# A change to a kernel

A Trainium2 kernel in raw Bass. Each change is traced through the code before it is run; then its result is given, and at the end why.

## The inputs

From the reference program:

~~~python
kernel_name = 'mk_gnn_resnorm_d2_gnn_r8_f70c3b'
~~~

The reference program's inputs, by name, type and shape:

~~~text
x: float32 [1250, 512]
src: int32 [21250]
dst: int32 [21250]
node_vec1: float32 [1250, 1]
L0_gnn_W1: float32 [512, 1024]
L0_gnn_b1: float32 [1024]
L0_gnn_W2: float32 [1024, 512]
L0_gnn_b2: float32 [512]
L0_gnn_eps: float32 [1]
L1_gnn_f_w1: float32 [64, 16]
L1_gnn_f_b1: float32 [16]
L1_gnn_f_w2: float32 [16, 16]
L1_gnn_f_b2: float32 [16]
L1_gnn_s1_w: float32 [4, 16, 512]
L1_gnn_s1_b: float32 [4, 512]
L1_gnn_b1_w: float32 [4, 16, 512]
L1_gnn_b1_b: float32 [4, 512]
L1_gnn_wq: float32 [4, 512, 512]
L1_gnn_bq: float32 [4, 512]
L1_gnn_wk: float32 [4, 512, 512]
L1_gnn_bk: float32 [4, 512]
L1_gnn_wv: float32 [4, 512, 512]
L1_gnn_bv: float32 [4, 512]
L1_gnn_wo: float32 [4, 512, 512]
L1_gnn_bo: float32 [4, 512]
L1_gnn_s2_w: float32 [4, 16, 512]
L1_gnn_s2_b: float32 [4, 512]
L1_gnn_b2_w: float32 [4, 16, 512]
L1_gnn_b2_b: float32 [4, 512]
L1_gnn_m_w1: float32 [4, 512, 512]
L1_gnn_m_b1: float32 [4, 512]
L1_gnn_m_w2: float32 [4, 512, 512]
L1_gnn_m_b2: float32 [4, 512]
~~~

## The kernel

This version passes the check below. Parts that the changes do not touch are left out, as marked.

~~~python
from contextlib import ExitStack
import numpy as np
import concourse.bass as bass
from concourse import mybir
ALU = mybir.AluOpType
ACT = mybir.ActivationFunctionType
AX = mybir.AxisListType
F32 = mybir.dt.float32
F32R = mybir.dt.float32r
BF16 = mybir.dt.bfloat16
F16 = mybir.dt.float16
I32 = mybir.dt.int32
P = 128
N = 1250
D = 512
E = 21250
H1 = 1024
L = 4
H = 4
KD = D // P
NT = -(-N // P)
NP = NT * P
ET = 125
NE = E // ET
HOT = 4
NEP = 2 * NE + 4
NOTHING = -1e30
LOWEST = -1e29
EPS = 1e-5
BANK = 512
ROUND = 12582912.0
TWO_PI = (6.28125, 0.0019353071693331003, 1.0253131677018246e-11)
GROUPS = [(0, 512), (512, 512), (1024, N - 1024)]
TILES_OF = [range(0, 4), range(4, 8), range(8, NT)]
NG = NT // 2
UNITS = [(g, h, s) for g in range(NG) for h in range(H) for s in range(2)]
def rows(t):
    return min(P, N - t * P)
ON_SCALAR = ("XT", "H", "M1", "T", "K")
ON_VECTOR = ("NB", "C1", "C2", "Y", "WO", "FS", "FB", "T", "M2", "Q", "K", "V")
STEPS = ("W", "OS", "QP", "N0", "SIN", "EXP", "AV", "S0")
MASK_PLACE = (0, 1, 2, 3, 4, 0, 2, 3, 4, 0)
def after(jobs, job, step):
    n = jobs.index(job) + 1
    return jobs[:n] + [step] + jobs[n:]
def l0_jobs():
    jobs = [("XT", t, 0) for t in range(NT)]
    jobs += [("NB", m, g) for g in range(3) for m in range(KD)]
    jobs += [("H", m, g) for g in range(3) for m in range(H1 // P)]
    for job, step in ((("H", 0, 2), "C2"), (("H", 1, 1), "C1")):
        for g in (2, 1, 0):
            jobs = after(jobs, job, (step, g, 0))
    jobs = after(jobs, ("H", 7, 0), ("SIN", 0, 0))
    jobs = after(jobs, ("H", 3, 1), ("EXP", 0, 0))
    return jobs
def turned_and_dense(product, dense, weights):
    jobs = []
    for i in range(NT + 1):
        mine = [(product, i, 0)] if i < NT else []
        if product != "Y":
            jobs += mine
# ... lines 62 to 73 left out
    jobs += [(dense, m, g) for g in (1, 2) for m in range(KD)]
    return jobs
def wo_m1_jobs():
    jobs = after(turned_and_dense("WO", "M1", "M1"), ("WO", 0, 0), ("AV", 0, 0))
    jobs = [("OS", t, 0) for t in range(2)] + jobs
    for t in range(2, NT):
        jobs.insert(jobs.index(("WO", t - 2, 0)), ("OS", t, 0))
    return after(jobs, ("M1", 1, 1), ("W", "M2", 0))
def qkv_jobs(product):
    jobs = turned_and_dense(product, "Q", "Q")
    jobs = after(jobs, ("Q", 1, 1), ("W", "K", 0))
    jobs += [("K", m, g) for g in range(3) for m in range(KD)]
    jobs = after(jobs, ("K", KD - 1, 1), ("W", "V", 0))
    jobs += [("V", t, 0) for t in range(NT)]
    jobs = after(jobs, ("V", NT - 3, 0), ("S0", 0, 0))
    for gh in range(2):
        jobs = after(jobs, ("V", 2 + gh, 0), ("QP", gh, 0))
    return jobs
def m2_last_jobs():
    return [("M2", t, 0) for t in range(NT)]
class Counts:
    def __init__(self, jobs, before=None):
        self.jobs, self.products, self.before = jobs, [], before
        first = before.next_bank if before else 0
        self.made, self.act_out, self.dve_out, self.bank = {}, {}, {}, {}
        made, act, dve = before.end if before else (0, 0, 0)
        for kind, a, b in jobs:
            if kind in ON_SCALAR:
                act += 1
                self.act_out[kind, a, b] = act
            if kind in ON_VECTOR:
                dve += 1
                self.dve_out[kind, a, b] = dve
            if kind in ON_SCALAR or kind in ON_VECTOR:
                made += 1
                self.made[kind, a, b] = made
                self.bank[kind, a, b] = (first + len(self.products)) % 8
                self.products.append((kind, a, b))
        self.end = (made, act, dve)
        self.next_bank = (first + len(self.products)) % 8
    def eight_before(self, n):
        if n >= 8:
            return self.products[n - 8], self
        if self.before:
            return self.before.products[n - 8], self.before
        return None, self
class Now:
    def __init__(self, made, act, dve, block):
        self.made, self.act, self.dve, self.block = made, act, dve, block
def gnn_kernel(nc, x_in, src, dst, noise, W1, b1, W2, b2, eps0, f_w1, f_b1, f_w2, f_b2, s1_w, s1_b,
               b1_w, b1_b, wq, bq, wk, bk, wv, bv, wo, bo, s2_w, s2_b, b2_w, b2_b, m_w1, m_b1,
               m_w2, m_b2, out):
    l0 = Counts(l0_jobs())
    qkv0 = Counts(qkv_jobs("Y"), l0)
    wo_m1 = Counts(wo_m1_jobs())
    m2_qkv = Counts(qkv_jobs("M2"), wo_m1)
    m2_last = Counts(m2_last_jobs(), wo_m1)
    start, per = qkv0.end, m2_qkv.end
    for counted in (qkv0, m2_qkv):
        assert all(counted.bank["V", t, 0] > 2 for t in range(NT - 3, NT))
    U = len(UNITS)
    GH = NG * H
    def now(i, eng=None):
        values = [i * per[n] + start[n] for n in range(3)]
        if eng is not None:
            values = [eng.snap(value) for value in values]
        return Now(*values, i)
    def y_stats(t):
        return 2 * t
    def n0_stats(t):
        return 2 * t + 1
    zero_now = Now(0, 0, 0, -1)
    last = now(L - 1)
    W_IN_BLOCK = {"WO": 3, "M1": 4, "M2": 5, "Q": 6, "K": 7, "V": 8}
    def w_index(kind, block):
        return 6 * block + W_IN_BLOCK[kind]
    def w_parts(kind, block):
        return (6 + KD - 1) * block + W_IN_BLOCK[kind] + 1 + (KD - 1) * (W_IN_BLOCK[kind] >= W_IN_BLOCK["WO"])
    def w_place(kind):
        return (W_IN_BLOCK[kind] + 1) % 2
    def w_loads(kind, block):
        c = W_IN_BLOCK[kind]
        return 3 * block + ((c + 1) // 2 if c % 2 else c // 2 + 1)
    x_first = nc.dram_tensor("x_first", (NT * P, D), F32, kind="Internal").ap()
    mask_dram = nc.dram_tensor("mask_dram", (NT, P, NP), F32, kind="Internal").ap()
    with ExitStack() as ctx:
        def sb(name, shape, dt=F32):
            return ctx.enter_context(nc.sbuf_tensor(name, shape, dt))
        def sem(name):
            return ctx.enter_context(nc.semaphore(name))
        ident = sb("ident", [P, P])
        rep = sb("rep", [P, P])
        stat6 = sb("stat6", [P, NT, 6])
        mv = sb("mv", [P, NT, 2])
        rstd = sb("rstd", [P, NT])
        ve = sb("ve", [P, NT])
        half = sb("half", [P, 1])
        small = sb("small", [P, 2, 4])
        eps1 = sb("eps1", [P, 1])
        table = sb("table", [1, NT + 1], I32)
        col_bias = sb("col_bias", [P, 3, KD])
        l0_bias = sb("l0_bias", [P, H1 // P])
        f_bias = sb("f_bias", [16, 2])
        SLAB = [("x", 20480), ("cond", 5024), ("q", 20480), ("kh", 40960), ("v", 20480), ("yp", 40960), ("q_parts", 4096), ("s_first", 5120),
                ("w", 32768), ("y", 6144), ("film", 4096), ("film_raw", 4096), ("row_bias", 6144)]
        base = -(-nc.sbuf_base // 32) * 32
        sb("slab", [P, sum(n for _, n in SLAB) // 4 + 8])
        offset = {}
        for name, size in SLAB:
            offset[name] = base
            base += size
        def at(part, plus, name, shape, dt=F32):
            return nc.alloc_sbuf_tensor_at(name, shape, dt, offset=offset[part] + plus)
        x = at("x", 0, "x", [P, NT, D])
        cond = at("cond", 0, "cond", [96, N], F32R)
        q = at("q", 0, "q", [P, KD, N])
        kh = at("kh", 0, "kh", [P, 2, KD, NP], F32R)
        v = at("v", 0, "v", [P, NT, D])
        yT = at("yp", 0, "yT", [P, 2, KD, N], F32R)
        pT = at("yp", 0, "pT", [P, 2, NT + 1, 2 * P])
        masks = [at("y", 0, "mask_y", [P, NP]), at("w", 0, "mask_w", [P, NP])] + [
            at("yp", 22528 + 5120 * n, f"mask_{n}", [P, NP]) for n in range(3)]
        q_parts = at("q_parts", 0, "q_parts", [P, 2, 2, 2 * P], F32R)
        w = at("w", 0, "w", [P, 2, 2, KD, D], F32R)
        w_raw = at("w", 0, "w_raw", [P, 2, 2, KD, D])
        s = at("w", 16384, "s", [P, 2, NP])
        s_first = at("s_first", 0, "s_first", [P, NP])
        def s_of(u):
            return s[0:rows(u % 2 + 2 * UNITS[u][0]), u % 2, :] if u else s_first[:]
        y = at("y", 0, "y", [P, 3, D])
        film = at("film", 0, "film", [96, 2 * D], F32R)
        film_raw = at("film_raw", 0, "film_raw_t", [96, 2 * D])
        row_bias = at("row_bias", 0, "row_bias_t", [P, 3, D])
        relu_out = v[:, 0:2, :]
        counts = at("kh", 0, "counts", [P, NT, NP])
        phase = at("yp", 20480, "phase", [64, 2, N])
        xT = at("q", 0, "xT", [P, KD, N])
        x_high = at("w", 0, "x_high", [P, NT, D], F32R)
        x_low = at("x", 0, "x_low", [P, NT, D], F32R)
        mask_out = at("yp", 20480, "mask_out", [P, 2, NP])
        mask_log = at("yp", 30720, "mask_log", [P, 2, NP])
        hidden = at("kh", 0, "hidden", [P, H1 // P, N])
        w1_l0 = at("w", 20480, "w1_l0", [P, KD, H1])
        w2_l0 = at("w", 0, "w2_l0", [P, H1 // P, D])
        x1 = at("v", 0, "x1", [P, NT, D])
        iota_n = at("yp", 0, "iota_n", [P, NP], F16)
        hot = at("yp", 2560, "hot", [P, HOT, NP + P], BF16)
        idx_rows = at("yp", 14848, "idx_rows", [P, 4, ET], I32)
        idx_f = at("yp", 16896, "idx_f", [P, 4, ET])
        span = at("yp", 18944, "span", [P, 4, NT])
        tl = at("yp", 19200, "tl", [NT, 2, NE])
        tl_iota = at("yp", 20608, "tl_iota", [NT, NE])
        tl_i32 = at("yp", 21504, "tl_i32", [NT, NE], I32)
        parts = at("yp", 24896, "parts", [1, 3, NT])
        most = at("yp", 25024, "most", [1, 1])
        spans = at("yp", 24832, "spans", [P, 4])
        bounds = at("yp", 24576, "bounds", [NT, 4])
        edge_of = at("yp", 24640, "edge_of", [NT, 2])
        edge_of_i = at("yp", 24672, "edge_of_i", [NT, 2], I32)
        earlier = at("yp", 24704, "earlier", [NT, NT])
        rel = at("v", 0, "rel", [NT, 3, NE])
        emb = at("v", 0, "emb", [64, KD, N])
        edge = at("film", 0, "edge", [ET, 2, NEP])
        f_mats = at("q_parts", 0, "f_mats", [64, 32])
        ps = ctx.enter_context(nc.psum_tensor("ps", [P, 8, BANK], F32))
        ps_flat = ps[:].rearrange("p b c -> p (b c)")
        idx_in, x_in_s, small_in, noise_in = sem("idx_in"), sem("x_loaded"), sem("small_in"), sem("noise_in")
        w1_in, w2_in, b2_in = sem("w1_in"), sem("w2_in"), sem("b2_in")
        consts = sem("consts")
        idx_t, tiles_s = sem("idx_transposed"), sem("edge_tables")
        bounds_ready, bounds_turned = sem("bounds_ready"), sem("bounds_turned")
        dv = sem("dve_step")
        hot_ready, hot_used = sem("hot_ready"), sem("hot_used")
        counts_out = sem("counts_out")
        cond_dve, cond_act = sem("cond_dve"), sem("cond_act")
        made = sem("product_made")
        act_out, dve_out = sem("copied_by_scalar"), sem("copied_by_vector")
        stat_s, mv_ready, rstd_ready, ve_s, biased = (
            sem("stats_made"), sem("mean_var_ready"), sem("rstd_ready"), sem("ve"), sem("bias_added"))
        x_high_done, x_split, x_whole = sem("x_high"), sem("x_split"), sem("x_whole_again")
        l0_twice, l0_ready = sem("x_twice"), sem("l0_normed")
        mask_ln, mask_dve, mask_ready, mask_saved = sem("mask_ln"), sem("mask_dve"), sem("mask_ready"), [sem(f"mask_saved_{n}") for n in range(2)]
        mask_in = [sem(f"mask_in_{n}") for n in range(5)]
        padded, tails_clear = sem("padding_cleared"), sem("tails_clear")
        w_in = [sem("w_in_first"), sem("w_in_second")]
        w_high, w_ready = sem("w_high"), sem("w_ready")
        bqk_in, mb1_in, film_in = sem("bq_bk_in"), sem("m_b1_in"), sem("film_in")
        bv_in, bo_in, mb2_in = sem("bv_in"), sem("bo_in"), sem("m_b2_in")
        film_hi, film_ready = sem("film_high"), sem("film_ready")
        q_high, q_ready = sem("q_high"), sem("q_ready")
        o_high, o_ready = sem("o_high"), sem("o_ready")
        h_high, h_ready = sem("h_high"), sem("h_ready")
        scored, masked, negm_s, exp_done = sem("scored"), sem("masked"), sem("neg_max"), sem("exp_done")
        den_s, rep_ready = sem("denominator"), sem("reciprocal_spread")
        turned, pT_out, summed, head_out = sem("turned"), sem("weights_out"), sem("summed"), sem("head_out")
        x1_saved, x1_in, x1_late, added, y_out, out_s = sem("x1_saved"), sem("x1_in"), sem("x1_late"), sem("x1_added"), sem("y_out"), sem("out_written")
        passed = sem("passed_waits")
        block = ctx.enter_context(nc.Block())
        EXACT = 4096
        CONSTS = 11
        QUADS_AT, BEFORE_AT = 2 ** 8, 2 ** 14
        TILES_DONE = 13
        def edge_tiles(eng, j):
            packed = eng.value_load(table[0:1, bass.ds(j, 1)], min_val=0, max_val=2 ** 24 - 1)
            first = eng.snap(packed & (QUADS_AT - 1)).with_bounds(min_val=0, max_val=NE - 1)
            quads = eng.snap((packed >> 8) & (BEFORE_AT // QUADS_AT - 1)).with_bounds(min_val=1, max_val=NE // HOT + 1)
            before = eng.snap(packed >> 14).with_bounds(min_val=0, max_val=NT * (NE // HOT + 1))
            return first, quads, before
        @block.sync
        def _(sp):
            for a, ind in enumerate((src, dst)):
                r = ind.rearrange("(t e) -> t e", e=ET)
                sp.dma_start(idx_rows[:, 2 * a, :], r[0:P]).then_inc(idx_in, 16)
                sp.dma_start(idx_rows[0:NE - P, 2 * a + 1, :], r[P:NE]).then_inc(idx_in, 16)
            sp.dma_start(x[:, 0:NT - 1, :], x_in[0:(NT - 1) * P].rearrange("(t p) d -> p t d", p=P)).then_inc(x_in_s, 16)
            sp.dma_start(x[0:rows(NT - 1), NT - 1, :], x_in[(NT - 1) * P:N]).then_inc(x_in_s, 16)
# ... lines 290 to 295 left out
            sp.dma_start(w1_l0[:], W1.rearrange("(k p) n -> p k n", p=P)).then_inc(w1_in, 16)
            sp.dma_start(row_bias[:, 2, :], b2.rearrange("(o n) -> o n", o=1).broadcast_to([P, D])).then_inc(b2_in, 16)
            def load_col(n, b, i, s_):
                sp.dma_start(col_bias[:, n, :], b[i].rearrange("(m p) -> p m", p=P),
                             allow_slow_non_contiguous=True).then_inc(s_, 16)
            def load_row(n, b, i, s_):
                sp.dma_start(row_bias[:, n, :], b[bass.ds(i, 1)].broadcast_to([P, D])).then_inc(s_, 16)
            def load_film(i, sw, sb_, bw, bb):
                for c, (wt, bt) in enumerate(((sw, sb_), (bw, bb))):
                    for r in range(3):
                        sp.dma_start(film_raw[32 * r:32 * r + 16, c * D:(c + 1) * D], wt[i]).then_inc(film_in, 16)
                        sp.dma_start(film_raw[32 * r + 16:32 * r + 17, c * D:(c + 1) * D], bt[bass.ds(i, 1)]).then_inc(film_in, 16)
            def load_w(kind, wt, i):
                p = w_place(kind)
                sp.dma_start(w_raw[:, p, 1, :, :], wt[i].rearrange("(k p) n -> p k n", p=P)).then_inc(w_in[p], 16)
# ... lines 311 to 333 left out
            def load_mask(t):
                sp.dma_start(masks[MASK_PLACE[t]][:], mask_dram[t]).then_inc(mask_in[MASK_PLACE[t]], 16)
            def attention_loads(jl, c, i):
                sp.wait_ge(made, c.made + jl.made["Q", KD - 1, 2])
                load_w("V", wv, i)
                load_mask(0)
                sp.wait_ge(made, c.made + jl.made["K", KD - 1, 2])
                load_w("WO", wo, i)
                load_mask(1)
            attention_loads(qkv0, zero_now, 0)
            def block_loads(c, more):
# ... lines 345 to 348 left out
                for t in range(2, NT):
                    if t >= 5:
                        old = max(n for n in range(t) if MASK_PLACE[n] == MASK_PLACE[t])
                        sp.wait_ge(masked, i * U + UNITS.index((old // 2, H - 1, old % 2)) + 1)
                    load_mask(t)
                sp.wait_ge(turned, i * U + U)
                load_w("M1", m_w1, i)
                if more:
# ... lines 357 to 379 left out
            for t in (*range(2, NT), 0, 1):
                if t == 2:
                    sp.wait_ge(summed, L * GH)
                elif t == 0:
                    sp.wait_ge(h_ready, L * 3 * KD)
                sp.dma_start(x1[0:rows(t), t, :], x_first[t * P:t * P + rows(t)]).then_inc(x1_in if t >= 2 else x1_late, 16)
            for t in range(NT):
                sp.wait_ge(y_out, t + 1)
# ... lines 388 to 390 left out
        def _(pool):
            nc.gpsimd.memset(ident[:], 0.0).then_inc(consts, 1)
            nc.gpsimd.memset(half[:], -0.5).then_inc(consts, 1)
            nc.gpsimd.memset(edge[:, 0, :], -1.0).then_inc(consts, 1)
            nc.gpsimd.memset(edge[:, 1, :], -1.0).then_inc(consts, 1)
            pool.wait_ge(consts, 4)
            nc.gpsimd.affine_select(out=ident[:], in_=ident[:], compare_op=ALU.not_equal, fill=1.0, base=0,
                                    pattern=[[-1, P]], channel_multiplier=1).then_inc(consts, 1)
            nc.gpsimd.iota(iota_n[:], [[1, NP]], base=0, channel_multiplier=0,
                           allow_small_or_imprecise_dtypes=True).then_inc(consts, 1)
            nc.gpsimd.iota(tl_i32[:], [[1, NE]], base=0, channel_multiplier=0).then_inc(consts, 1)
# ... lines 402 to 404 left out
            nc.gpsimd.affine_select(out=earlier[:], in_=earlier[:], compare_op=ALU.is_gt, fill=0.0, base=0,
                                    pattern=[[1, NT]], channel_multiplier=-1).then_inc(consts, 1)
            nc.gpsimd.iota(rep[0:32, 0:1].bitcast(I32), [[0, 1]], base=1, channel_multiplier=1).then_inc(consts, 1)
            def rstd_of(t, n):
                R = rows(t)
                pool.wait_ge(mv_ready, n + 1)
                pool.sem_inc(passed)
                nc.gpsimd.tensor_scalar(ve[0:R, t:t + 1], mv[0:R, t, 1:2], EPS, None, ALU.add).then_inc(ve_s, 1)
                pool.wait_ge(ve_s, n + 1)
                nc.gpsimd.tensor_tensor(rstd[0:R, t:t + 1], ve[0:R, t:t + 1], half[0:R, :], ALU.pow).then_inc(rstd_ready, 1)
            def split_film(n):
                pool.wait_ge(film_in, (n + 1) * 12 * 16)
                pool.sem_inc(passed)
                nc.gpsimd.tensor_copy(film[:], film_raw[:]).then_inc(film_hi, 1)
                pool.wait_ge(film_hi, n + 1)
                nc.gpsimd.tensor_tensor(film[64:96, :], film_raw[64:96, :], film[64:96, :].bitcast(F32),
                                        ALU.subtract).then_inc(film_ready, 1)
                pool.wait_ge(film_ready, n + 1)
            nc.gpsimd.memset(film_raw[:], 0.0).then_inc(padded, 1)
            pool.wait_ge(padded, 1)
            nc.gpsimd.affine_select(out=film_raw[0:32, 0:D], in_=film_raw[0:32, 0:D], compare_op=ALU.not_equal, fill=1.0,
                                    base=-17, pattern=[[0, D]], channel_multiplier=1).then_inc(padded, 1)
            pool.wait_ge(made, l0.made["XT", NT - 1, 0])
# ... lines 428 to 438 left out
            for t in range(NT):
# ... lines 440 to 443 left out
                pool.wait_ge(l0_twice, 2 * t + 1)
                nc.gpsimd.tensor_tensor(xt, xt, row_bias[0:rows(t), 2, :], ALU.add).then_inc(l0_twice, 1)
            split_film(0)
            for t in range(NT):
                rstd_of(t, y_stats(t))
                rstd_of(t, n0_stats(t))
            def add_bias(t, jl, c, row):
                R = rows(t)
                pool.wait_ge(dve_out, c.dve + jl.dve_out["FS", t, 0])
                nc.gpsimd.tensor_tensor(x[0:R, t, :], x[0:R, t, :], row_bias[0:R, row, :], ALU.add).then_inc(biased, 1)
            pool.wait_ge(x1_saved, 16 * NT)
            pool.wait_ge(bo_in, 16)
            for t in range(NT):
                add_bias(t, qkv0, zero_now, 1)
            def split_head_outputs(t, i):
                tile = slice(t * P, t * P + rows(t))
                pool.wait_ge(o_high, i * NT + t + 1)
                nc.gpsimd.tensor_tensor(kh[:, 1, :, tile], q[:, :, tile], kh[:, 0, :, tile].bitcast(F32),
                                        ALU.subtract).then_inc(o_ready, 1)
# ... lines 463 to 488 left out
            for t in (*range(2, NT), 0, 1):
                R = rows(t)
# ... lines 491 to 499 left out
        def _(act):
            for t in range(NT):
                R = rows(t)
# ... lines 503 to 509 left out
            with act.Fori(0, NT // 2) as jj:
                for place in range(2):
# ... lines 512 to 514 left out
                    nc.scalar.copy(counts[:, :, bass.ds(j * P, P)],
                                   ps_flat[:, BANK * 3 * place:BANK * 3 * place + NP].rearrange("p (i d) -> p i d", d=P)
                                   ).then_inc(counts_out, 1)
            for t in range(NT):
# ... lines 519 to 536 left out
            def q_part(gh, i, queries_out=None):
                g, h = gh // H, gh % H
                wd = rows(2 * g) + rows(2 * g + 1)
                if gh < 2:
                    act.wait_ge(dve_out, queries_out)
                else:
                    act.wait_ge(scored, i * U + 2 * gh - 2)
                nc.scalar.copy(q_parts[:, gh % 2, 0, 0:wd], q[:, h, g * 2 * P:g * 2 * P + wd]).then_inc(q_high, 1)
            def split_head_outputs(t, i):
                R = rows(t)
                act.wait_ge(head_out, i * GH + (t // 2 + 1) * H)
                nc.scalar.copy(kh[:, 0, :, t * P:t * P + R], q[:, :, t * P:t * P + R]).then_inc(o_high, 1)
            def exp(u, i):
                g, h, k = UNITS[u]
                R = rows(2 * g + k)
                act.wait_ge(negm_s, i * U + u + 1)
                nc.scalar.activation(s_of(u), s_of(u), ACT.Exp, bias=small[0:R, u % 2, 1:2],
                                     accum_out=small[0:R, u % 2, 2:3]).then_inc(exp_done, 1)
            def products(jl, c, norm):
                for kind, a, b in jl.jobs:
                    if kind == "S0":
                        exp(0, c.block + 1)
                    if kind == "QP":
                        q_part(a, c.block + 1, c.dve + jl.dve_out["Q", KD - 1, 2])
                    elif kind == "W":
                        p = w_place(a)
                        n = w_index(a, c.block)
                        act.wait_ge(w_in[p], w_loads(a, c.block) * 16)
                        nc.scalar.copy(w[:, p, 0, :, :], w_raw[:, p, 1, :, :]).then_inc(w_high, 1)
                    elif kind == "OS":
                        if a >= 2:
                            split_head_outputs(a, c.block)
                    elif kind in ON_SCALAR:
                        act.wait_ge(made, c.made + jl.made[kind, a, b])
                        bank = ps[:, jl.bank[kind, a, b], :]
                        if kind == "T":
                            R = rows(a)
                            nc.scalar.copy(yT[:, 0, :, a * P:a * P + R],
                                           bank.rearrange("p (k r) -> p k r", r=P)[:, :, 0:R]).then_inc(act_out, 1)
                        elif kind == "K":
                            c0, cn = GROUPS[b]
                            if (a, b) == (0, 0):
                                act.wait_ge(bqk_in, c.block * 32 + 64)
                            nc.scalar.activation(kh[:, 0, a, c0:c0 + cn], bank[:, 0:cn], ACT.Identity,
                                                 bias=col_bias[:, 1, a:a + 1]).then_inc(act_out, 1)
                        else:
                            c0, cn = GROUPS[b]
                            n = b * KD + a
                            if n == 0:
                                act.wait_ge(mb1_in, c.block * 16 + 16)
                            if n >= 2:
                                act.wait_ge(h_ready, c.block * 3 * KD + n - 1)
                            nc.scalar.activation(relu_out[:, n % 2, 0:cn], bank[:, 0:cn], ACT.Relu,
                                                 bias=col_bias[:, 2, a:a + 1]).then_inc(act_out, 1)
                            act.wait_ge(act_out, c.act + jl.act_out[kind, a, b])
                            nc.scalar.copy(kh[:, 0, a, c0:c0 + cn], relu_out[:, n % 2, 0:cn]).then_inc(h_high, 1)
            def attention(c):
                i = c.block
                for u, (g, h, k) in enumerate(UNITS):
# ... lines 596 to 604 left out
                    R = rows(2 * g + k)
                    act.wait_ge(turned, i * U + u + 1)
                    if gh >= 2 and k == 0:
                        act.wait_ge(head_out, i * GH + gh - 1)
                    turn = ps_flat[:, 3 * BANK:3 * BANK + (NT + 1) * P].rearrange("p (t r) -> p t r", r=P)
                    nc.scalar.copy(pT[:, gh % 2, :, k * P:k * P + R], turn[:, :, 0:R]).then_inc(pT_out, 1)
                    if 0 <= u - U // 2 < KD:
                        p, k = w_place("WO"), u - U // 2
# ... lines 613 to 623 left out
        def _(dve):
            step = [0]
            def chain(ins):
                step[0] += 1
                ins.then_inc(dv, 1)
                dve.wait_ge(dv, step[0])
# ... lines 630 to 673 left out
            with dve.Fori(0, NT // 2) as jj:
                blocks = [(dve.snap((jj * 2 + n) * P), *edge_tiles(dve, jj * 2 + n)) for n in range(2)]
                for block_start, first, quads, before in blocks:
                    with dve.Fori(0, quads) as k:
                        t = dve.snap(first + k * HOT)
                        n = dve.snap((before + k) * HOT)
                        for m in range(HOT):
                            dve.wait_ge(hot_used, n + m + 1)
                            nc.vector.tensor_scalar(hot[0:ET, m, 0:NP], iota_n[0:ET], edge[:, 0, bass.ds(t + m, 1)], None,
                                                    ALU.is_equal)
                            nc.vector.tensor_scalar(hot[0:ET, m, NP:NP + P], iota_n[0:ET, bass.ds(block_start, P)],
                                                    edge[:, 1, bass.ds(t + m, 1)], None, ALU.is_equal).then_inc(hot_ready, 1)
            def stats_begin(t):
                nc.vector.bn_stats(stat6[0:rows(t), t, :], x[0:rows(t), t, :]).then_inc(stat_s, 1)
            def stats_end(t, n):
                R = rows(t)
                dve.wait_ge(stat_s, n + 1)
                dve.sem_inc(passed)
                nc.vector.bn_aggr(mv[0:R, t, :], stat6[0:R, t, :]).then_inc(mv_ready, 1)
            def stats(t, n):
                stats_begin(t)
                stats_end(t, n)
            def mask_tile(t):
                if t == 0:
                    dve.wait_ge(counts_out, NT + 2)
                if t >= 2:
                    dve.wait_ge(mask_saved[t % 2], 16 * (t // 2))
                nc.vector.tensor_scalar(mask_log[:, t % 2, :], counts[:, t, :], 1.0, None, ALU.max).then_inc(mask_dve, 1)
                nc.vector.tensor_scalar(mask_out[:, t % 2, :], counts[:, t, :], 0.5, NOTHING, ALU.is_lt,
                                        ALU.mult).then_inc(mask_dve, 1)
                dve.wait_ge(mask_dve, 2 * t + 2)
                dve.wait_ge(mask_ln, t + 1)
                nc.vector.tensor_tensor(mask_out[:, t % 2, :], mask_out[:, t % 2, :], mask_log[:, t % 2, :],
                                        ALU.add).then_inc(mask_ready, 1)
            def noise_phases():
                freq = rep[0:32, 1:2]
                chain(nc.vector.tensor_copy(freq, rep[0:32, 0:1].bitcast(I32)))
                chain(nc.vector.tensor_scalar(freq, freq, float(np.float32(2.0 * np.pi / 16)), None, ALU.mult))
                dve.wait_ge(noise_in, 16)
# ... lines 713 to 723 left out
            def silu():
                dve.wait_ge(dve_out, l0.dve_out["C1", 2, 0])
                dve.sem_inc(cond_dve, 1)
                dve.wait_ge(cond_act, 3)
                chain(nc.vector.tensor_scalar(emb[0:16, 1, :], emb[0:16, 1, :], 1.0, None, ALU.add))
                chain(nc.vector.reciprocal(emb[0:16, 1, :], emb[0:16, 1, :]))
                nc.vector.tensor_tensor(emb[0:16, 2, :], emb[0:16, 0, :], emb[0:16, 1, :], ALU.mult).then_inc(cond_dve, 1)
                chain(nc.vector.memset(emb[0:32, 3, :], 1.0))
            def condition_parts():
                dve.wait_ge(dve_out, l0.dve_out["C2", 2, 0])
                nc.vector.tensor_copy(cond[0:32, :], emb[0:32, 3, :]).then_inc(cond_dve, 1)
                dve.wait_ge(cond_dve, 5)
                nc.vector.tensor_copy(cond[64:96, :], emb[0:32, 3, :]).then_inc(cond_dve, 1)
                nc.vector.tensor_tensor(cond[32:64, :], emb[0:32, 3, :], cond[0:32, :].bitcast(F32),
                                        ALU.subtract).then_inc(cond_dve, 1)
                dve.wait_ge(cond_dve, 7)
            for kind, a, b in l0.jobs:
                if kind not in ON_VECTOR:
                    continue
                if kind == "NB" and b * KD + a < NT:
                    mask_tile(b * KD + a)
                c0, cn = GROUPS[b if kind == "NB" else a]
                if (kind, a, b) == ("C1", 0, 0):
                    noise_phases()
# ... lines 748 to 754 left out
                elif kind == "C1":
                    nc.vector.tensor_scalar(emb[0:16, 0, c0:c0 + cn], bank[0:16, 0:cn], f_bias[:, 0:1], None,
                                            ALU.add).then_inc(dve_out, 1)
                    if a == 2:
                        silu()
                else:
                    nc.vector.tensor_scalar(emb[0:16, 3, c0:c0 + cn], bank[0:16, 0:cn], f_bias[:, 1:2], None,
                                            ALU.add).then_inc(dve_out, 1)
# ... lines 763 to 765 left out
            def q_part(gh, i):
                g, h = gh // H, gh % H
                wd = rows(2 * g) + rows(2 * g + 1)
                dve.wait_ge(q_high, i * GH + gh + 1)
                nc.vector.tensor_tensor(q_parts[:, gh % 2, 1, 0:wd], q[:, h, g * 2 * P:g * 2 * P + wd],
                                        q_parts[:, gh % 2, 0, 0:wd].bitcast(F32), ALU.subtract).then_inc(q_ready, 1)
            def mask(u, i):
                g, h, k = UNITS[u]
                t = 2 * g + k
                R = rows(t)
# ... lines 776 to 780 left out
                if u >= 2:
                    dve.wait_ge(turned, i * U + u - 1)
                dve.sem_inc(passed)
                nc.vector.tensor_tensor_reduce(s_of(u), ps_flat[0:R, 0:NP], masks[MASK_PLACE[t]][0:R, :],
                                               1.0, LOWEST, ALU.add, ALU.max, small[0:R, u % 2, 0:1]).then_inc(masked, 1)
                dve.wait_ge(masked, i * U + u + 1)
                nc.vector.tensor_scalar(small[0:R, u % 2, 1:2], small[0:R, u % 2, 0:1], -1.0, None,
                                        ALU.mult).then_inc(negm_s, 1)
            def head_output(gh, i):
                g, h = gh // H, gh % H
                wd = rows(2 * g) + rows(2 * g + 1)
                dve.wait_ge(summed, i * GH + gh + 1)
                dve.wait_ge(pT_out, i * U + 2 * gh + 2)
                nc.vector.tensor_tensor(q[:, h, g * 2 * P:g * 2 * P + wd], ps[:, 6 + gh % 2, 0:wd],
                                        pT[:, gh % 2, NT, 0:wd], ALU.mult).then_inc(head_out, 1)
            def products(jl, c, norm):
                before = (norm + 1) * NT
                for kind, a, b in jl.jobs:
                    R = rows(a) if kind in ("Y", "N0", "T", "V", "WO", "M2") else P
# ... lines 800 to 817 left out
                    if kind == "N0":
# ... lines 819 to 823 left out
                        if a == NT - 1:
                            nc.vector.memset(kh[:, :, :, N:NP].bitcast(F32), 0.0).then_inc(tails_clear, 1)
                            dve.wait_ge(tails_clear, 2)
                        continue
# ... lines 828 to 834 left out
                    if kind == "FS":
                        norm_tile(jl, c, before + a if jl is not qkv0 else n0_stats(a), a,
                                  None if jl is qkv0 or a == NT - 1 else before + a + 1)
                        continue
                    if kind == "FB":
# ... lines 840 to 845 left out
                    if kind == "T":
                        turned_tile = bank.rearrange("p (k r) -> p k r", r=P)[:, :, 0:R]
                        high = yT[:, 0, :, a * P:a * P + R].bitcast(F32)
                        nc.vector.tensor_tensor(yT[:, 1, :, a * P:a * P + R], turned_tile, high,
                                                ALU.subtract).then_inc(dve_out, 1)
                    elif kind == "Q":
# ... lines 852 to 861 left out
                    elif kind == "V":
                        if a == 0:
                            dve.wait_ge(bv_in, c.block * 16 + 32)
                        nc.vector.tensor_tensor(v[0:R, a, :], bank[0:R, :], row_bias[0:R, 0, :],
                                                ALU.add).then_inc(dve_out, 1)
                    elif kind == "Y":
# ... lines 868 to 870 left out
                        stats(a, y_stats(a))
                    else:
                        second = kind == "M2"
                        if jl is m2_last:
# ... lines 875 to 883 left out
            def last_norm(t):
                R = rows(t)
                dve.wait_ge(rstd_ready, (2 * L + 1) * NT + t + 1)
                nc.vector.tensor_scalar(x[0:R, t, :], x[0:R, t, :], mv[0:R, t, 0:1], rstd[0:R, t:t + 1],
                                        ALU.subtract, ALU.mult).then_inc(y_out, 1)
            def norm_tile(jl, c, n, a, n_next):
                R = rows(a)
# ... lines 891 to 905 left out
            def attention(c):
                i = c.block
                for u, (g, h, k) in enumerate(UNITS):
                    R = rows(2 * g + k)
# ... lines 910 to 915 left out
                    if u >= 1:
                        dve.wait_ge(turned, i * U + u)
                    nc.vector.tensor_scalar(rep[0:R, :], ident[0:R, :], 0.0, small[0:R, u % 2, 3:4], ALU.mult,
                                            ALU.add).then_inc(rep_ready, 1)
                    if u + 1 < U:
# ... lines 921 to 939 left out
            last_norm(NT - 1)
        @block.tensor
        def _(pe):
            mm = nc.tensor.matmul
            def bank_of(jl, key, c):
                old, its = jl.eight_before(jl.products.index(key))
                if old in its.dve_out:
                    pe.wait_ge(dve_out, c.dve + its.dve_out[old])
                elif old is not None:
                    pe.wait_ge(act_out, c.act + its.act_out[old])
                return ps[:, jl.bank[key], :]
            pe.wait_ge(consts, 6)
            pe.wait_ge(tiles_s, 8)
            for a in range(2):
                nc.tensor.transpose(ps[0:ET, a, 0:P], idx_f[:, 2 * a, :], ident[:])
                nc.tensor.transpose(ps[0:ET, a, P:NE], idx_f[0:NE - P, 2 * a + 1, :], ident[0:NE - P, 0:NE - P])
            for a in range(2):
                nc.tensor.transpose(ps[0:NT, 2 + a, 0:P], span[:, a, :], ident[:])
                mine = nc.tensor.transpose(ps[0:NT, 2 + a, P:NE], span[0:NE - P, 2 + a, :], ident[0:NE - P, 0:NE - P])
            mine.then_inc(idx_t, 1)
            pe.wait_ge(consts, CONSTS)
            pe.wait_ge(bounds_ready, 1)
            for a, (value, onto) in enumerate(((0, ident), (1, ident), (1, earlier))):
                mine = mm(ps[0:1, 4, a * NT:(a + 1) * NT], bounds[:, value:value + 1], onto[0:NT, 0:NT], start=True, stop=True)
            mine.then_inc(bounds_turned, 1)
            pe.wait_ge(tiles_s, TILES_DONE)
            pe.wait_ge(x_in_s, 32)
            for t in range(NT):
                R = rows(t)
                bank = bank_of(l0, ("XT", t, 0), zero_now)
                for k in range(KD):
                    mine = nc.tensor.transpose(bank[:, k * P:k * P + R], x[0:R, t, k * P:(k + 1) * P], ident[0:R, 0:R])
                mine.then_inc(made, 1)
            pe.wait_ge(act_out, NT)
            def count_block(j, place, quads, before):
                pe.wait_ge(counts_out, j + 1)
                def quad(n, first):
                    for m in range(HOT):
                        pe.wait_ge(hot_ready, n + m + 1)
                        for i in range(NT):
                            c0 = place * 3 * BANK + i * P
                            mine = mm(ps_flat[:, c0:c0 + P], hot[0:ET, m, i * P:(i + 1) * P], hot[0:ET, m, NP:NP + P],
                                      start=first and m == 0 and i % 4 == 0, stop=True, skip_group_check=True)
                        mine.then_inc(hot_used, 1)
# ... lines 984 to 993 left out
            def neighbour_sums(left, right):
                for kind, a, b in l0.jobs:
                    if kind == "NB":
                        c0, cn = GROUPS[b]
                        bank = bank_of(l0, (kind, a, b), zero_now)
                        for n in range(2):
                            for k in range(NT):
                                R = rows(k)
                                mine = mm(bank[:, 0:cn], left[n](R, k)[:, a * P:(a + 1) * P], right(counts[0:R, k, c0:c0 + cn]),
                                          start=(n == 0 and k == 0), stop=(n == 1 and k == NT - 1))
                        mine.then_inc(made, 1)
# ... lines 1005 to 1010 left out
            for kind, a, b in l0.jobs:
                if kind in STEPS or kind in ("XT", "NB"):
                    continue
                bank = bank_of(l0, (kind, a, b), zero_now)
                if kind == "C1":
                    pe.wait_ge(cond_act, 2)
                    pe.wait_ge(small_in, 16 * 6)
                    c0, cn = GROUPS[a]
                    mine = mm(bank[0:16, 0:cn], f_mats[0:64, 0:16], phase[0:64, 0, c0:c0 + cn], start=True, stop=True)
                elif kind == "C2":
                    pe.wait_ge(cond_dve, 4)
                    c0, cn = GROUPS[a]
                    mine = mm(bank[0:16, 0:cn], f_mats[0:16, 16:32], emb[0:16, 2, c0:c0 + cn], start=True, stop=True)
                elif kind == "H":
                    c0, cn = GROUPS[b]
                    if a == 0:
                        pe.wait_ge(w1_in, 16)
                        pe.wait_ge(dve_out, l0.dve_out["NB", KD - 1, b])
                    for k in range(KD):
                        mine = mm(bank[:, 0:cn], w1_l0[:, k, a * P:(a + 1) * P], q[:, k, c0:c0 + cn],
                                  start=(k == 0), stop=(k == KD - 1))
                mine.then_inc(made, 1)
            PARTS = ((1, 0), (0, 1), (0, 0))
            def three_passes(to, left, right, first=True, final=True):
                for n, (a, b) in enumerate(PARTS):
                    mine = mm(to, left(a), right(b), start=first and n == 0, stop=final and n == 2)
                return mine
            def scores(u, i):
                g, h, k = UNITS[u]
                R = rows(2 * g + k)
                gh = u // 2
                if k == 0:
                    pe.wait_ge(q_ready, i * GH + gh + 1)
                if u >= 1:
                    pe.wait_ge(masked, i * U + u)
                for b, (c0, cn) in enumerate(((0, 512), (512, 512), (1024, 256))):
                    mine = three_passes(ps[0:R, b, 0:cn], lambda n: q_parts[:, gh % 2, n, k * P:k * P + R],
                                        lambda n: kh[:, n, h, c0:c0 + cn])
                mine.then_inc(scored, 1)
            def weigh(gh, part, i):
                g, h = gh // H, gh % H
                wd = rows(2 * g) + rows(2 * g + 1)
                if part == 0:
                    pe.wait_ge(pT_out, i * U + 2 * gh + 2)
                    if gh >= 2:
                        pe.wait_ge(head_out, i * GH + gh - 1)
                for t in range(5 * part, 5 * part + 5):
                    mine = mm(ps[:, 6 + gh % 2, 0:wd], v[:, t, h * P:(h + 1) * P], pT[:, gh % 2, t, 0:wd],
                              start=(t == 0), stop=(t == NT - 1))
                if part == 1:
                    mine.then_inc(summed, 1)
            def products(jl, c, norm):
                for kind, a, b in jl.jobs:
                    if kind == "AV":
                        for part in range(2):
                            weigh(GH - 1, part, c.block)
                    if kind == "S0":
                        pe.wait_ge(dve_out, c.dve + jl.dve_out["V", NT - 4, 0])
                        pe.wait_ge(tails_clear, 2)
                        scores(0, c.block + 1)
                    if kind in STEPS:
                        continue
                    if kind == "WO" and a == 2:
                        pe.wait_ge(head_out, c.block * GH + GH)
                    bank = bank_of(jl, (kind, a, b), c)
                    if kind in ("FS", "FB"):
                        R = rows(a)
                        if a == 0 and kind == "FS":
                            pe.wait_ge(film_ready, norm + 1)
                            if jl is qkv0:
                                pe.wait_ge(cond_dve, 7)
                        c0 = 0 if kind == "FS" else D
                        mine = mm(bank[0:R, :], cond[:, a * P:a * P + R], film[:, c0:c0 + D], start=True, stop=True)
                    elif kind == "Y":
                        R = rows(a)
                        if a == 0:
                            pe.wait_ge(w2_in, 16)
                        pe.wait_ge(act_out, l0.act_out["H", H1 // P - 1, min(a // 4, 2)])
                        for k in range(H1 // P):
                            mine = mm(bank[0:R, :], hidden[:, k, a * P:a * P + R], w2_l0[:, k, :], start=(k == 0),
                                      stop=(k == H1 // P - 1))
                    elif kind == "T":
                        R = rows(a)
                        pe.wait_ge(dve_out, c.dve + jl.dve_out["FB", a, 0])
                        for k in range(KD):
                            mine = nc.tensor.transpose(bank[:, k * P:k * P + R], y[0:R, a % 3, k * P:(k + 1) * P],
                                                       ident[0:R, 0:R])
                    elif kind in ("Q", "K", "M1"):
                        c0, cn = GROUPS[b]
                        p = w_place(kind)
                        if (a, b) == (0, 0):
                            pe.wait_ge(w_ready, w_parts(kind, c.block))
                        if a == 0 and kind != "K":
                            pe.wait_ge(dve_out, c.dve + jl.dve_out["T", TILES_OF[b][-1], 0])
                        for k in range(KD):
                            mine = three_passes(bank[:, 0:cn], lambda n: w[:, p, n, k, a * P:(a + 1) * P],
                                                lambda n: yT[:, n, k, c0:c0 + cn], k == 0, k == KD - 1)
                    else:
                        R = rows(a)
                        p = w_place(kind)
                        left = yT if kind == "V" else kh
                        if a == 0:
                            pe.wait_ge(w_ready, w_parts(kind, c.block))
                        if kind == "WO":
                            pe.wait_ge(o_ready, c.block * NT + a + 1)
                        if kind == "M2":
                            pe.wait_ge(h_ready, c.block * 3 * KD + KD * (min(a // 4, 2) + 1))
                        for k in range(KD):
                            mine = three_passes(bank[0:R, :], lambda n: left[:, n, k, a * P:a * P + R],
                                                lambda n: w[:, p, n, k, :], k == 0, k == KD - 1)
                    mine.then_inc(made, 1)
            def attention(c):
                i = c.block
                pe.wait_ge(dve_out, c.dve)
                for u, (g, h, k) in enumerate(UNITS):
                    R = rows(2 * g + k)
                    if u + 1 < U:
                        scores(u + 1, i)
                    if u >= 2:
                        weigh(u // 2 - 1, k, i)
                    pe.wait_ge(exp_done, i * U + u + 1)
                    pe.wait_ge(rep_ready, i * U + u + 1)
                    if u >= 1:
                        pe.wait_ge(pT_out, i * U + u)
                    turn = ps_flat[:, 3 * BANK:]
                    for t in range(NT):
                        nc.tensor.transpose(turn[:, t * P:t * P + R], s_of(u)[:, t * P:(t + 1) * P], ident[0:R, 0:R])
                    nc.tensor.transpose(turn[:, NT * P:NT * P + R], rep[0:R, :], ident[0:R, 0:R]).then_inc(turned, 1)
            products(qkv0, zero_now, 0)
            with pe.Fori(0, L - 1) as i:
                c = now(i, pe)
                attention(c)
                products(wo_m1, c, 2 * i + 1)
                products(m2_qkv, c, 2 * i + 2)
            attention(last)
            products(wo_m1, last, 2 * L - 1)
            products(m2_last, last, 2 * L)
_INS = ['x', 'src', 'dst', 'node_vec1', 'L0_gnn_W1', 'L0_gnn_b1', 'L0_gnn_W2', 'L0_gnn_b2', 'L0_gnn_eps',
        'L1_gnn_f_w1', 'L1_gnn_f_b1', 'L1_gnn_f_w2', 'L1_gnn_f_b2', 'L1_gnn_s1_w', 'L1_gnn_s1_b', 'L1_gnn_b1_w',
        'L1_gnn_b1_b', 'L1_gnn_wq', 'L1_gnn_bq', 'L1_gnn_wk', 'L1_gnn_bk', 'L1_gnn_wv', 'L1_gnn_bv', 'L1_gnn_wo',
        'L1_gnn_bo', 'L1_gnn_s2_w', 'L1_gnn_s2_b', 'L1_gnn_b2_w', 'L1_gnn_b2_b', 'L1_gnn_m_w1', 'L1_gnn_m_b1',
        'L1_gnn_m_w2', 'L1_gnn_m_b2']
def kernel(**inputs):
    import numpy as _np
    import concourse.bacc as _bacc
    from concourse import mybir as _mybir
    from concourse.bass_utils import run_bass_kernel_spmd as _run
    nc = _bacc.Bacc("TRN2", target_bir_lowering=False, num_devices=1)
    arrays, args = {}, []
    for name in _INS:
        a = _np.ascontiguousarray(inputs[name])
        arrays[f"in_{name}_dram"] = a
        args.append(nc.dram_tensor(f"in_{name}_dram", a.shape, _mybir.dt.from_np(a.dtype), kind="ExternalInput").ap())
    args.append(nc.dram_tensor("out_dram", (N, D), F32, kind="ExternalOutput").ap())
    gnn_kernel(nc, *args)
    r = _run(nc, [arrays], core_ids=[0])
    return r.results[0]["out_dram"]
~~~

## The check

Each version is built for the chip and then run in the instruction-level simulator with its race detector on. The run must end, and the outputs must be finite and agree with the reference within bounds. A version can fail by a data race, a semaphore race, a deadlock, NaN or inf, wrong values, a read of memory that it has not written, or a refusal by the build. The simulator fills memory that was never written with NaN and refuses most reads of bytes that still belong to an earlier tile.

## Change 1, to the kernel above

~~~diff
--- before.py
+++ after.py
@@ -161,8 +161,6 @@
             return ctx.enter_context(nc.sbuf_tensor(name, shape, dt))
         def sem(name):
             return ctx.enter_context(nc.semaphore(name))
-        ident = sb("ident", [P, P])
-        rep = sb("rep", [P, P])
         stat6 = sb("stat6", [P, NT, 6])
         mv = sb("mv", [P, NT, 2])
         rstd = sb("rstd", [P, NT])
@@ -175,7 +173,7 @@
         l0_bias = sb("l0_bias", [P, H1 // P])
         f_bias = sb("f_bias", [16, 2])
         SLAB = [("x", 20480), ("cond", 5024), ("q", 20480), ("kh", 40960), ("v", 20480), ("yp", 40960), ("q_parts", 4096), ("s_first", 5120),
-                ("w", 32768), ("y", 6144), ("film", 4096), ("film_raw", 4096), ("row_bias", 6144)]
+                ("w", 32768), ("y", 6144), ("film", 4096), ("film_raw", 4096), ("row_bias", 6144), ("ident", 512), ("rep", 512)]
         base = -(-nc.sbuf_base // 32) * 32
         sb("slab", [P, sum(n for _, n in SLAB) // 4 + 8])
         offset = {}
@@ -184,6 +182,10 @@
             base += size
         def at(part, plus, name, shape, dt=F32):
             return nc.alloc_sbuf_tensor_at(name, shape, dt, offset=offset[part] + plus)
+        ident = at("ident", 0, "ident", [P, P])
+        ident_bits = at("ident", 0, "ident_bits", [P, P], F32R)
+        rep = at("rep", 0, "rep", [P, P])
+        rep_bits = at("rep", 0, "rep_bits", [P, P], F32R)
         x = at("x", 0, "x", [P, NT, D])
         cond = at("cond", 0, "cond", [96, N], F32R)
         q = at("q", 0, "q", [P, KD, N])
@@ -198,9 +200,14 @@
         w_raw = at("w", 0, "w_raw", [P, 2, 2, KD, D])
         s = at("w", 16384, "s", [P, 2, NP])
         s_first = at("s_first", 0, "s_first", [P, NP])
+        s_bits = at("w", 16384, "s_bits", [P, 2, NP], F32R)
+        s_first_bits = at("s_first", 0, "s_first_bits", [P, NP], F32R)
         def s_of(u):
             return s[0:rows(u % 2 + 2 * UNITS[u][0]), u % 2, :] if u else s_first[:]
+        def bits_of(u):
+            return s_bits[0:rows(u % 2 + 2 * UNITS[u][0]), u % 2, :] if u else s_first_bits[:]
         y = at("y", 0, "y", [P, 3, D])
+        y_bits = at("y", 0, "y_bits", [P, 3, D], F32R)
         film = at("film", 0, "film", [96, 2 * D], F32R)
         film_raw = at("film_raw", 0, "film_raw_t", [96, 2 * D])
         row_bias = at("row_bias", 0, "row_bias_t", [P, 3, D])
@@ -1093,8 +1100,8 @@
                         R = rows(a)
                         pe.wait_ge(dve_out, c.dve + jl.dve_out["FB", a, 0])
                         for k in range(KD):
-                            mine = nc.tensor.transpose(bank[:, k * P:k * P + R], y[0:R, a % 3, k * P:(k + 1) * P],
-                                                       ident[0:R, 0:R])
+                            mine = nc.tensor.transpose(bank[:, k * P:k * P + R].bitcast(F32R), y_bits[0:R, a % 3, k * P:(k + 1) * P],
+                                                       ident_bits[0:R, 0:R])
                     elif kind in ("Q", "K", "M1"):
                         c0, cn = GROUPS[b]
                         p = w_place(kind)
@@ -1134,8 +1141,8 @@
                         pe.wait_ge(pT_out, i * U + u)
                     turn = ps_flat[:, 3 * BANK:]
                     for t in range(NT):
-                        nc.tensor.transpose(turn[:, t * P:t * P + R], s_of(u)[:, t * P:(t + 1) * P], ident[0:R, 0:R])
-                    nc.tensor.transpose(turn[:, NT * P:NT * P + R], rep[0:R, :], ident[0:R, 0:R]).then_inc(turned, 1)
+                        nc.tensor.transpose(turn[:, t * P:t * P + R].bitcast(F32R), bits_of(u)[:, t * P:(t + 1) * P], ident_bits[0:R, 0:R])
+                    nc.tensor.transpose(turn[:, NT * P:NT * P + R].bitcast(F32R), rep_bits[0:R, :], ident_bits[0:R, 0:R]).then_inc(turned, 1)
             products(qkv0, zero_now, 0)
             with pe.Fori(0, L - 1) as i:
                 c = now(i, pe)
~~~

### Trace

1. The diff, in order.
 - `ident` and `rep` lose their own `sb` allocations.
 - `SLAB` gains `("ident", 512), ("rep", 512)` at its end.
 - `ident`, `rep` and F32R twins `ident_bits`, `rep_bits` are placed by `at`.
 - `s_bits` (w+16384), `s_first_bits`, `bits_of` and `y_bits` are F32R twins of `s`, `s_first`, `s_of` and `y`.
 - The `T` transposes read `y_bits` and `ident_bits`, and write the bank as F32R.
 - The attention transposes read `bits_of(u)`, `rep_bits` and `ident_bits`, and write `turn` (banks 3 to 5) as F32R.
 - No semaphore, wait or increment changes.

2. Does the space still fit? The old slab parts, added in order, are 20480, 25504, 45984, 86944, 107424, 148384, 152480, 157600, 190368, 196512, 200608, 204704 and 210848. With the two new parts the sum is 211872, and the 8 extra words make 211904. The small tensors, each padded to 32 bytes, are stat6 256, mv 96, rstd 64, ve 64, half 32, small 32, eps1 32, table 64, col_bias 64, l0_bias 32 and f_bias 32, in all 768. The total is 212672. The Trainium skill gives about 208 KiB usable per partition, which is 212992 bytes. Before the change, 1024 bytes stood outside the slab and 210880 inside, which is also 212672 with the small tensors. The sum is the same and it fits.

3. Do the new parts overlap anything? `offset["ident"]` is base+210848 and `offset["rep"]` is base+211360, ending at base+211872. The `at` placements that borrow a neighbour's bytes must stop short of that.
 - `film_raw` and `row_bias` end at base+210848 exactly: `row_bias` is 3*512*4 = 6144 bytes.
 - `edge` at `film` is 2*NEP*4 with NE = 170 and NEP = 344, so 2752 bytes inside 4096.
 - `w1_l0` at w+20480 takes 16384 bytes, reaching w+36864. The `w` part is 32768, so it spills 4096 bytes into `y`, whose size is 6144.
 - `x_high` at w takes 20480.
 - `mask_w` takes 5120, and `mask_y` takes 5120 of 6144.
 None reaches `ident`. 210848 is 6589*32, so alignment to 32 is kept.

4. Is any name used before it is defined? `ident` and `rep` are now made after `at` is defined, and their first uses are inside the engine blocks, such as `nc.gpsimd.memset(ident[:], 0.0)`. `rep[0:32, 0:1].bitcast(I32)` and `freq = rep[0:32, 1:2]` need only a [P, P] F32 tensor, which `rep` still is.

5. Who writes the bytes under the `_bits` names? No instruction writes these names; the bytes come through the F32 twins.
 - `ident` is written by the pool, by memset and by the `affine_select` with fill 1.0. The tensor queue's `pe.wait_ge(consts, 6)` and later `pe.wait_ge(consts, CONSTS)` precede every bits read.
 - `y` slot a % 3 is finished at `FB`, ordered by `pe.wait_ge(dve_out, c.dve + jl.dve_out["FB", a, 0])`, which stands unchanged in front of the `T` transposes.
 - The weights in `s_of(u)` are ordered by `pe.wait_ge(exp_done, i * U + u + 1)`.
 - `rep` rows 0:R are ordered by `pe.wait_ge(rep_ready, i * U + u + 1)`.
 The addresses are equal: `s_bits` uses w+16384 like `s`, and the others use plus 0. A read tracked by bytes is therefore covered.

6. Are the row ranges the same? For u = 0, `bits_of` returns `s_first_bits[:]`, 128 rows, as rows(0) = 128. For a middle u such as 17, g = 2, h = 0, k = 1: the row count is rows(1 + 4) = 128 in slot 1. For the last u = 39, g = 4, k = 1: rows(9) = 1250 - 1152 = 98, slot 1. `ident_bits[0:98, 0:98]` matches. Columns 0 to 1279 are written by the `tensor_tensor_reduce` over `ps_flat[0:R, 0:NP]` into `s_of(u)` and then by the Exp. Unwritten rows are not read.

7. Can a later writer overtake the faster transposes? `rep` is rewritten for u after `dve.wait_ge(turned, i * U + u)`. The next scores in `s_of(u+2)` wait for `turned` at i*U + u + 1. `turned` is raised by the `rep_bits` transpose, the eleventh and last in its group, and the skill states that matmuls complete in program order. `turn` is rewritten after `pe.wait_ge(pT_out, i * U + u)`. `y` is rewritten on left-out lines of `norm_tile`, which the diff does not touch; the `T` product still raises `made` on its last transpose. A shorter transpose changes time only.

8. Are the operands legal? Input and identity are both F32R and the output is bitcast to F32R, so the dtypes agree. The skill says transposes write the input dtype uncast, and the element is 4 bytes, so the pairing of 1- and 2-byte elements does not arise. Output starts are multiples of 512 bytes; widths are 128 or 98, both even. For `turn`, t = 0..3 lies in bank 3, 4..7 in bank 4 and 8..10 in bank 5, and no output crosses a bank. `T` writes k*128 with k = 0..3 into one bank.

9. Could the build demand that an F32R operand come from an instruction that writes F32R? The kernel's other F32R tensors are written as such, for example `film` by `tensor_copy` and `q_parts` by a scalar copy. But `kh[:, :, :, N:NP].bitcast(F32)` is memset as F32 and then read as F32R by `scores`, so an F32 write beneath an F32R read is already accepted there. The separate tensors give no F32 writer under the `_bits` names. The Trainium skill does not state such a rule, so this stays the open risk.

10. Could values change? If the transpose moves bits, the `yT` and `pT` inputs are equal to before. This matters because `T` computes `turned_tile` minus `high` to keep the low part. The uncast write of step 8 supports exactness. If F32R were rounded on the way, the low part of `y` would be lost, leaving a small relative error, not an evident break. The 1.0 of the identity is exact in any format.

11. Weighing: space, overlap, row ranges and banks close on printed lines, and so does ordering, save for the rewrites of `y` on left-out lines. The riskiest new access is `bits_of(u)` read as F32R beside an F32 writer, closed for order by `pe.wait_ge(exp_done, i * U + u + 1)` and for bytes by the equal offset 16384 in `w`. What remains is a builder rule on rounded F32R operands, or a rounding. The forecast is that the version passes.

Verdict before the run: it passes the check (chance of passing: 77 in 100).

### Result

The version read memory that it had not written, or went out of bounds.

~~~text
RuntimeError: Attempt to read data for sbuf tensor ident_bits_50 (id: 19) accessed memory that's potentially conflicting with
  - ident_49 (line 184, 
~~~

## Trying a fix

The message says that a read named `ident_bits_50` (id 19) met bytes still belonging to `ident_49`; 184 goes with `ident_49` and is the `return nc.alloc_sbuf_tensor_at(...)` line inside `at`. The rest of the message is cut. The pool writes `ident`; nothing writes `ident_bits`. The changed `T` transposes are the first printed reads of it. Step 5 took equal addresses for enough, but ownership goes by placed tensor: a semaphore orders a read and does not hand the bytes to another name. `y_bits`, `rep_bits`, `s_bits` and `s_first_bits` are likewise read under names that nothing writes, though the message names only `ident_bits`. This repair reads through the writing tensor, viewed as F32R with `bitcast`, as `kh` and `rep` are already viewed in other dtypes. Declaring the writers' outputs F32R instead could round `y` and the weights, so the view belongs on the reads.

~~~diff
--- before.py
+++ after.py
@@ -184,7 +184,5 @@
             return nc.alloc_sbuf_tensor_at(name, shape, dt, offset=offset[part] + plus)
         ident = at("ident", 0, "ident", [P, P])
-        ident_bits = at("ident", 0, "ident_bits", [P, P], F32R)
         rep = at("rep", 0, "rep", [P, P])
-        rep_bits = at("rep", 0, "rep_bits", [P, P], F32R)
         x = at("x", 0, "x", [P, NT, D])
         cond = at("cond", 0, "cond", [96, N], F32R)
@@ -201,12 +199,9 @@
         s = at("w", 16384, "s", [P, 2, NP])
         s_first = at("s_first", 0, "s_first", [P, NP])
-        s_bits = at("w", 16384, "s_bits", [P, 2, NP], F32R)
-        s_first_bits = at("s_first", 0, "s_first_bits", [P, NP], F32R)
         def s_of(u):
             return s[0:rows(u % 2 + 2 * UNITS[u][0]), u % 2, :] if u else s_first[:]
         def bits_of(u):
-            return s_bits[0:rows(u % 2 + 2 * UNITS[u][0]), u % 2, :] if u else s_first_bits[:]
+            return s_of(u).bitcast(F32R)
         y = at("y", 0, "y", [P, 3, D])
-        y_bits = at("y", 0, "y_bits", [P, 3, D], F32R)
         film = at("film", 0, "film", [96, 2 * D], F32R)
         film_raw = at("film_raw", 0, "film_raw_t", [96, 2 * D])
@@ -1101,6 +1096,7 @@
                         pe.wait_ge(dve_out, c.dve + jl.dve_out["FB", a, 0])
                         for k in range(KD):
-                            mine = nc.tensor.transpose(bank[:, k * P:k * P + R].bitcast(F32R), y_bits[0:R, a % 3, k * P:(k + 1) * P],
-                                                       ident_bits[0:R, 0:R])
+                            mine = nc.tensor.transpose(bank[:, k * P:k * P + R].bitcast(F32R),
+                                                       y[0:R, a % 3, k * P:(k + 1) * P].bitcast(F32R),
+                                                       ident[0:R, 0:R].bitcast(F32R))
                     elif kind in ("Q", "K", "M1"):
                         c0, cn = GROUPS[b]
@@ -1142,6 +1138,8 @@
                     turn = ps_flat[:, 3 * BANK:]
                     for t in range(NT):
-                        nc.tensor.transpose(turn[:, t * P:t * P + R].bitcast(F32R), bits_of(u)[:, t * P:(t + 1) * P], ident_bits[0:R, 0:R])
-                    nc.tensor.transpose(turn[:, NT * P:NT * P + R].bitcast(F32R), rep_bits[0:R, :], ident_bits[0:R, 0:R]).then_inc(turned, 1)
+                        nc.tensor.transpose(turn[:, t * P:t * P + R].bitcast(F32R), bits_of(u)[:, t * P:(t + 1) * P],
+                                            ident[0:R, 0:R].bitcast(F32R))
+                    nc.tensor.transpose(turn[:, NT * P:NT * P + R].bitcast(F32R), rep[0:R, :].bitcast(F32R),
+                                        ident[0:R, 0:R].bitcast(F32R)).then_inc(turned, 1)
             products(qkv0, zero_now, 0)
             with pe.Fori(0, L - 1) as i:
~~~

Each F32R read now names the tensor that was written, so ownership and the unchanged waits agree; space, addresses and counts stay as they were. The new risk is a build rule that F32R operands come from F32R writers, which the twins may have hidden. The F32 memset beneath `kh` speaks against a strict rule, but covers only a memset. A rounding transpose could also lose the low part. A pass is somewhat more likely than not. Chance of passing: 64 in 100.

The patched version was refused by the build.

~~~text
DOES NOT COMPILE: [INTERNAL_ERROR] [NCC_INLA001] Unhandled exception with message: === BIR verification failed ===
Reason: Instruction output is consumed by FP32r matmult I-7148 but is not rounded to FP32r
Instruction: I-405
Opcode: TensorScalarAffineSelect
Instruction Source: (TensorScalarAffineSelect: I-405)Source Kernel "kernel:"File "kernel.py",line 399
Output index: 0
Argument AP:
Access Pattern: [[128,128],[1,128]]
Offset: 0
Memory Location: {ident_49}@SB<0,228128>(128x512)#Internal DebugInfo: <ident_49||[128, 128]>
[cut]
~~~

### A second try, on top of the first

The first try's patch fell short: the run stopped in the build, so its ownership cure was never simulated, and the build rule named in its forecast struck. The message, cut at its end, says that I-405, the `affine_select` writing `ident_49` at line 399, feeds FP32r matmult I-7148 without rounding to FP32r. Every compute writer beneath an F32R read must write F32R; other names escaped this only by having no writer. Rounding `ident` is exact, since it holds 0 and 1. The Exp can write F32R twins of `s` and `s_first`, which the transposes then read. Rounding `y` would destroy the remainder that `turned_tile` minus `high` keeps, and rounding `rep` would scale a whole row's error, so those two F32R reads are themselves the fault and return to F32.

~~~diff
--- before.py
+++ after.py
@@ -199,8 +199,10 @@
         s = at("w", 16384, "s", [P, 2, NP])
         s_first = at("s_first", 0, "s_first", [P, NP])
+        s_bits = at("w", 16384, "s_bits", [P, 2, NP], F32R)
+        s_first_bits = at("s_first", 0, "s_first_bits", [P, NP], F32R)
         def s_of(u):
             return s[0:rows(u % 2 + 2 * UNITS[u][0]), u % 2, :] if u else s_first[:]
         def bits_of(u):
-            return s_of(u).bitcast(F32R)
+            return s_bits[0:rows(u % 2 + 2 * UNITS[u][0]), u % 2, :] if u else s_first_bits[:]
         y = at("y", 0, "y", [P, 3, D])
         film = at("film", 0, "film", [96, 2 * D], F32R)
@@ -397,5 +399,5 @@
             nc.gpsimd.memset(edge[:, 1, :], -1.0).then_inc(consts, 1)
             pool.wait_ge(consts, 4)
-            nc.gpsimd.affine_select(out=ident[:], in_=ident[:], compare_op=ALU.not_equal, fill=1.0, base=0,
+            nc.gpsimd.affine_select(out=ident[:].bitcast(F32R), in_=ident[:], compare_op=ALU.not_equal, fill=1.0, base=0,
                                     pattern=[[-1, P]], channel_multiplier=1).then_inc(consts, 1)
             nc.gpsimd.iota(iota_n[:], [[1, NP]], base=0, channel_multiplier=0,
@@ -553,5 +555,5 @@
                 R = rows(2 * g + k)
                 act.wait_ge(negm_s, i * U + u + 1)
-                nc.scalar.activation(s_of(u), s_of(u), ACT.Exp, bias=small[0:R, u % 2, 1:2],
+                nc.scalar.activation(bits_of(u), s_of(u), ACT.Exp, bias=small[0:R, u % 2, 1:2],
                                      accum_out=small[0:R, u % 2, 2:3]).then_inc(exp_done, 1)
             def products(jl, c, norm):
@@ -1096,7 +1098,6 @@
                         pe.wait_ge(dve_out, c.dve + jl.dve_out["FB", a, 0])
                         for k in range(KD):
-                            mine = nc.tensor.transpose(bank[:, k * P:k * P + R].bitcast(F32R),
-                                                       y[0:R, a % 3, k * P:(k + 1) * P].bitcast(F32R),
-                                                       ident[0:R, 0:R].bitcast(F32R))
+                            mine = nc.tensor.transpose(bank[:, k * P:k * P + R], y[0:R, a % 3, k * P:(k + 1) * P],
+                                                       ident[0:R, 0:R])
                     elif kind in ("Q", "K", "M1"):
                         c0, cn = GROUPS[b]
@@ -1140,6 +1141,5 @@
                         nc.tensor.transpose(turn[:, t * P:t * P + R].bitcast(F32R), bits_of(u)[:, t * P:(t + 1) * P],
                                             ident[0:R, 0:R].bitcast(F32R))
-                    nc.tensor.transpose(turn[:, NT * P:NT * P + R].bitcast(F32R), rep[0:R, :].bitcast(F32R),
-                                        ident[0:R, 0:R].bitcast(F32R)).then_inc(turned, 1)
+                    nc.tensor.transpose(turn[:, NT * P:NT * P + R], rep[0:R, :], ident[0:R, 0:R]).then_inc(turned, 1)
             products(qkv0, zero_now, 0)
             with pe.Fori(0, L - 1) as i:
~~~

The Exp becomes the only writer named `s_bits` or `s_first_bits`, so both the rounding rule and byte ownership are met, and `ident` is written as F32R without loss. Space and waits are unchanged. The memset beneath `ident` is likely exempt, as the one beneath `kh` is. Risks are the bounds on rounded softmax weights, an `affine_select` with differing dtypes, and the in-place write through a twin. A pass is moderately likely. Chance of passing: 66 in 100.

The patched version passed the check.

The run confirms the patched version under simulator and build; it was not run on a chip. The fault is cured for `s`, `s_first` and `ident`, at the price of rounded softmax weights and of the F32R reads of `y` and `rep`. That those two had to go was not tested alone: the refusal shown names only `ident`, and the lines that finish `y` are left out. "Every compute writer" is too wide: `kh[:, :, :, N:NP].bitcast(F32)` is memset as F32 beneath an F32R read.

## Why change 1 failed

Two rules decide the case: the first stopped change 1, the second its first patch. By the first message and the stated check, bytes belong to the tensor that wrote them, and an equal address does not carry them to another name. By the build's refusal, the build can demand that the output of a compute instruction such as `affine_select` be written as F32R when an F32R matmul or transpose consumes it. The F32 memset beneath `kh` passes.

Before the change, the `T` and attention transposes read `y`, `s_of(u)`, `rep` and `ident` as F32 under their writers' names, so neither rule was touched.

On a chip the refused read does no harm by itself. The Trainium skill describes an operand as a start address with steps, the twin has the same address, and waits such as `pe.wait_ge(consts, 6)` order the writes first. Whether the F32R transpose is exact was not run.

The trace in hindsight. Step 5 went wrong. It established that "No instruction writes these names" and then closed with "A read tracked by bytes is therefore covered", assuming without a check that equal offsets suffice. The stated refusal of bytes that "still belong to an earlier tile" argued against that.

Step 9 named the second fault as its open risk, and the build bore it out once the reads went to the written names. Its precedent was weak: the F32 write beneath `kh` is a memset, and the refusal fell on `affine_select`. Its sentence "The separate tensors give no F32 writer under the `_bits` names" took as a comfort what the simulator refuses.

The printed code shows the working form. `nc.scalar.copy(w[:, p, 0, :, :], w_raw[:, p, 1, :, :])` writes part 0 under the F32R name `w`, which the matmuls read. The patched version's Exp does the same for `s_bits`.

Step 11 repeats the error with "for bytes by the equal offset 16384". Step 3 has a slip that changes nothing: only `row_bias` ends at base+210848, while `film_raw` ends at base+204704.

To carry over. When a change adds a second `alloc_sbuf_tensor_at` name over live bytes to read them in another dtype, look for a write under that very name before its first read. A bitcast view of the written tensor avoids that fault, but for an F32R matmul or transpose the build can demand that the compute instruction that produced the bytes also write F32R, as it did here for the `affine_select` on `ident` and not for the memset beneath `kh`; then ask whether its rounding can be borne.
